# A change to a kernel

A Trainium2 kernel in raw Bass. Each change is traced through the code before it is run; then its result is given, and at the end why.

## The inputs

From the reference program:

~~~python
kernel_name = 'mk_conv_preact_d1_conv_nchw256_r4_664ca6'
_drawn_inputs = setup_inputs
def setup_inputs(seed: int=0):
    np.random.seed(seed)
    _w = jnp.asarray
    def _rec_inputs():
        import jax
        import jax.numpy as jnp
        _gk = jax.random.key(seed)
        x = -0.0003929 + 0.9999 * jax.random.normal(jax.random.fold_in(_gk, 1), (16, 64, 16, 16), jnp.float32)
        return x
    x = _rec_inputs()
    def _L0_conv_setup():
        import jax, jax.numpy as jnp
        import numpy as np
        HEADS = 8
        DIM_HEAD = 16
        DIM = 64
        HIDDEN = HEADS * DIM_HEAD
        EPS = 1e-05
        def group_norm(x, w, b, groups, eps=EPS):
            B, C, H, W = x.shape
            xg = x.reshape(B, groups, C // groups, H, W)
            mu = xg.mean(axis=(2, 3, 4), keepdims=True)
            var = xg.var(axis=(2, 3, 4), keepdims=True)
            xg = (xg - mu) * jax.lax.rsqrt(var + eps)
            x = xg.reshape(B, C, H, W)
            return x * w[None, :, None, None] + b[None, :, None, None]
        key = jax.random.key(seed)
        ks = jax.random.split(key, 4)
        B, H, W = (16, 16, 16)
        x = jax.random.normal(ks[0], (B, DIM, H, W), dtype=jnp.float32)
        qkv_w = jax.random.normal(ks[1], (3 * HIDDEN, DIM), dtype=jnp.float32) * 0.02
        qkv_b = jnp.zeros((3 * HIDDEN,), dtype=jnp.float32)
        out_w = jax.random.normal(ks[2], (DIM, HIDDEN), dtype=jnp.float32) * 0.02
        out_b = jnp.zeros((DIM,), dtype=jnp.float32)
        gn1_w = jnp.ones((DIM,), dtype=jnp.float32)
        gn1_b = jnp.zeros((DIM,), dtype=jnp.float32)
        gn2_w = jnp.ones((DIM,), dtype=jnp.float32)
        gn2_b = jnp.zeros((DIM,), dtype=jnp.float32)
        return {'x': x, 'gn1_w': gn1_w, 'gn1_b': gn1_b, 'qkv_w': qkv_w, 'qkv_b': qkv_b, 'out_w': out_w, 'out_b': out_b, 'gn2_w': gn2_w, 'gn2_b': gn2_b}
    _L0_conv_all = _L0_conv_setup()
    _L0_conv_in = {k: v for k, v in _L0_conv_all.items() if k in ('gn1_w', 'gn1_b', 'qkv_w', 'qkv_b', 'out_w', 'out_b', 'gn2_w', 'gn2_b')}
    del _L0_conv_all
    return {'x': x, 'L0_conv_gn1_w': _L0_conv_in['gn1_w'], 'L0_conv_gn1_b': _L0_conv_in['gn1_b'], 'L0_conv_qkv_w': _L0_conv_in['qkv_w'], 'L0_conv_qkv_b': _L0_conv_in['qkv_b'], 'L0_conv_out_w': _L0_conv_in['out_w'], 'L0_conv_out_b': _L0_conv_in['out_b'], 'L0_conv_gn2_w': _L0_conv_in['gn2_w'], 'L0_conv_gn2_b': _L0_conv_in['gn2_b']}
def setup_inputs(seed=0):
    import zlib
    import numpy as np
    out = dict(_drawn_inputs(seed))
    spreads = {'L0_conv_gn1_w': (1.0, 0.6),
     'L0_conv_gn1_b': (0.0, 0.507),
     'L0_conv_qkv_b': (0.0, 0.1),
     'L0_conv_out_b': (0.0, 0.1),
     'L0_conv_gn2_w': (1.0, 0.2),
     'L0_conv_gn2_b': (0.0, 0.1)}
    factors = {'L0_conv_qkv_w': 3.233}
    for name, (base, spread) in spreads.items():
        noise = np.random.default_rng([zlib.crc32(name.encode()), seed]).standard_normal(out[name].shape)
        drawn = base * np.exp(spread * noise) if base else spread * noise
        out[name] = jnp.asarray(drawn.astype(out[name].dtype))
    for name, factor in factors.items():
        out[name] = (out[name] * factor).astype(out[name].dtype)
    return out
~~~

## The kernel

This version passes the check below. Parts that the changes do not touch are left out, as marked.

~~~python
import numpy as np
import concourse.bass as bass
import concourse.mybir as mybir
from contextlib import ExitStack
F32 = mybir.dt.float32
F32R = mybir.dt.float32r
ALU = mybir.AluOpType
ACT = mybir.ActivationFunctionType
AX = mybir.AxisListType
IMAGES, CHANNELS, SIDE = 16, 64, 16
PIX = SIDE * SIDE
HEADS, DIM = 8, 16
HIDDEN = HEADS * DIM
PAIRS = IMAGES // 2
P = 2 * CHANNELS
CHUNKS = PIX // 128
BLOCKS = 2 * CHUNKS
GROUPS = 32
GROUP_CH = CHANNELS // GROUPS
EPS = 1e-5
QSCALE = DIM ** -0.5
GROUPED = ((0, 1), (1, 2), (2, 4), (4, 8))
DMA = 16
GN1_W, GN1_B, OUT_B, GN2_W, GN2_B, LOW_ROW, PARAMS = range(7)
TILE = 64
TILES = HIDDEN // TILE
CENTER, AVG_IMAGE, MATRICES = slice(0, P), slice(P, 2 * P), 2 * P + TILE
HEAD_MASK = slice(2 * P, 2 * P + TILE)
Q, KV = slice(0, HIDDEN), slice(HIDDEN, 3 * HIDDEN)
FOLDS = CHANNELS + 1
IMAGE_SIZE = CHANNELS * PIX
EARLY = 2
WARM = (7, 3, 2, 3)
def attention_kernel(nc, x, params, weights, b_qkv, matrices, out):
    ctx = ExitStack()
    with ctx:
        def sb(name, shape, dt=F32):
            return ctx.enter_context(nc.sbuf_tensor(name, shape, dt))
        def sem(name):
            return ctx.enter_context(nc.semaphore(name))
        def bank(name, shape):
            return ctx.enter_context(nc.psum_tensor(name, shape, F32))
        x_sb = sb("x_sb", [P, PAIRS, PIX])
        par_avg = sb("par_avg", [P, PARAMS + P])
        par, avg_group = par_avg[:, 0:PARAMS], par_avg[:, PARAMS:PARAMS + P]
        mats = sb("mats", [P, MATRICES])
        w_all = sb("w_all", [P, 3 * HIDDEN + FOLDS])
        w_f, wo_sb = w_all[:, 0:3 * HIDDEN], w_all[:, 3 * HIDDEN:]
        brow = sb("brow", [P, 3 * HIDDEN])
        bhigh = sb("bhigh", [P, 3 * HIDDEN], F32R)
        bsplit = sb("bsplit", [P, 3 * HIDDEN], F32R)
        ones = sb("ones", [P, 512], F32R)
        scales = sb("scales", [P, 512], F32R)
        xstat = sb("xstat", [P, PAIRS, 6])
        xmv = sb("xmv", [P, PAIRS, 2])
        dev = sb("dev", [P, PAIRS])
        dev2 = sb("dev2", [P, PAIRS])
        gvar = sb("gvar", [P, PAIRS])
        minus_mean_x = sb("minus_mean_x", [P, PAIRS])
        scaled_mean = sb("scaled_mean", [P, PAIRS])
        pow_in = sb("pow_in", [P, 2, PAIRS])
        rstd = sb("rstd", [P, 2, PAIRS])
        minus_half = sb("minus_half", [P, PAIRS])
        coef_a = sb("coef_a", [P, PAIRS])
        mean_a = sb("mean_a", [P, PAIRS])
        coef_b = sb("coef_b", [P, PAIRS])
# ... lines 67 to 84 left out
        obc = sb("obc", [P, 1])
# ... lines 86 to 93 left out
        res = sb("res", [P, PAIRS, PIX])
        kv_ps = [bank(f"kv_ps{u}", [128, 2, CHUNKS, 2, HEADS, DIM]) for u in range(2)]
        q_ps = bank("q_ps", [128, 2, 2, PIX])
        o_ps = [bank(f"o_ps{u}", [128, 512]) for u in range(2)]
        MEAN, VAR = PIX + 2 * TILE, PIX + 2 * TILE + 1
        AVG, OBC = 512 - 2 * PAIRS, 512 - 2 * PAIRS - 1
        gavg_banks = (o_ps[0], o_ps[1]) * 2
        x_in = [sem(f"x_in{n}") for n in range(len(GROUPED))]
        par_in, mats_in, w_in, b_in = (sem(n) for n in ("par_in", "mats_in", "w_in", "b_in"))
        half_ready, b_zero, ones_ready, scales_ready = sem("half_ready"), sem("b_zero"), sem("ones_ready"), sem("scales_ready")
        w_ready, bhigh_ready, b_ready = sem("w_ready"), sem("bhigh_ready"), sem("b_ready")
        wsum_step, wsum_ready = sem("wsum_step"), sem("wsum_ready")
        obc_ready = sem("obc_ready")
        xstat_ready, xmv_ready, gavg_done = sem("xstat_ready"), sem("xmv_ready"), sem("gavg_done")
        dev_ready, dev2_ready, gvar_ready = sem("dev_ready"), sem("dev2_ready"), sem("gvar_ready")
        mean_x_ready, scaled_ready = sem("mean_x_ready"), sem("scaled_ready")
        pow_ready, rstd_ready, mean_a_ready = sem("pow_ready"), sem("rstd_ready"), sem("mean_a_ready")
        pow0_ready, rstd0_ready, mean_r_ready = sem("pow0_ready"), sem("rstd0_ready"), sem("mean_r_ready")
        coef_ready, rest_ready = sem("coef_ready"), sem("rest_ready")
# ... lines 113 to 126 left out
        def rows(image):
            return slice(image * CHANNELS, (image + 1) * CHANNELS)
        def folded(image):
            return slice(image * FOLDS, (image + 1) * FOLDS)
        def context_of(r):
            return o_ps[r][:, PIX:PIX + 2 * TILE].rearrange("p (i d) -> p i d", i=2)
        def there(p):
            return 0 <= p < PAIRS
        def wait(eng, semaphore, value):
            if value > 0:
                eng.wait_ge(semaphore, value)
        def group_of(p):
            return next(g for g, (a, b) in enumerate(GROUPED) if p < b)
        def of(tensor, p):
            return tensor[:, p:p + 1]
        block = ctx.enter_context(nc.Block())
        @block.sync
        def _(sp):
            x_pair = x.rearrange("(p b) c n -> p (b c) n", b=2)
            o_pair = out.rearrange("(p b) c n -> p (b c) n", b=2)
            for n, (a, b) in enumerate(GROUPED):
                sp.dma_start(x_sb[:, a:b, :], x_pair[a:b].rearrange("p c n -> c p n")).then_inc(x_in[n], DMA)
            for p in range(PAIRS):
                sp.wait_ge(res_ready, p + 1)
                sp.dma_start(o_pair[p], res[:, p, :]).then_inc(stored, DMA)
            sp.wait_ge(stored, DMA * PAIRS)
        @block.gpsimd
        def _(pool):
            nc.gpsimd.memset(minus_half[:], -0.5).then_inc(half_ready, 1)
            nc.gpsimd.memset(scales[:].bitcast(F32), QSCALE).then_inc(scales_ready, 1)
            def group_rstd(g):
                a, b = GROUPED[g]
                pool.wait_ge(pow_ready, g + 1)
                nc.gpsimd.tensor_tensor(rstd[:, 1, a:b], pow_in[:, 1, a:b], minus_half[:, a:b],
                                        ALU.pow).then_inc(rstd_ready, 1)
            def residual_rstd():
                pool.wait_ge(pow0_ready, 1)
                nc.gpsimd.tensor_tensor(rstd[:, 0, :], pow_in[:, 0, :], minus_half[:],
                                        ALU.pow).then_inc(rstd0_ready, 1)
            def key_sums(p):
                if not 0 <= p < PAIRS - 1:
                    return
                r = p % 2
                pool.wait_ge(kexp_ready, p + 1)
                wait(pool, tree_step, 3 * p)
                e = ek[:, r, :].rearrange("p (g d) -> p g d", d=DIM)
                nc.gpsimd.tensor_tensor(tree[:], e[:, :, 0:8], e[:, :, 8:16], ALU.add).then_inc(tree_step, 1)
                pool.wait_ge(tree_step, 3 * p + 1)
                nc.gpsimd.tensor_tensor(tree2[:], tree[:, :, 0:4], tree[:, :, 4:8],
                                        ALU.add).then_inc(tree_step, 1)
                pool.wait_ge(tree_step, 3 * p + 2)
                wait(pool, ksum_ready, p)
                nc.gpsimd.tensor_tensor(tree3[:], tree2[:, :, 0:2], tree2[:, :, 2:4],
                                        ALU.add).then_inc(tree_step, 1)
                pool.wait_ge(tree_step, 3 * p + 3)
                wait(pool, rks_ready, p - 1)
                nc.gpsimd.tensor_tensor(ks[:, r, :], tree3[:, :, 0], tree3[:, :, 1],
                                        ALU.add).then_inc(ksum_ready, 1)
            def gn2_scale(p):
                if not there(p):
                    return
                r = p % 2
                pool.wait_ge(ve_ready, p + 1)
                wait(pool, coef_o_ready, p - 1)
                nc.gpsimd.tensor_tensor(orstd[:, r:r + 1], ve[:, r:r + 1], minus_half[:, 0:1],
                                        ALU.pow).then_inc(gn2_ready, 1)
            def residual(p):
                if not there(p):
                    return
                pool.wait_ge(rest_ready, 1)
                nc.gpsimd.tensor_scalar(skip[:, p, :], x_sb[:, p, :], of(coef_p, p), of(rest0, p),
                                        ALU.mult, ALU.add).then_inc(skip_ready, 1)
            pool.wait_ge(half_ready, 1)
            group_rstd(0)
            group_rstd(1)
            key_sums(0)
            group_rstd(2)
            key_sums(1)
            group_rstd(3)
            residual_rstd()
            key_sums(2)
            for i in range(3, PAIRS):
                residual(i - 3)
                gn2_scale(i - 3)
                key_sums(i)
            residual(PAIRS - 3)
            gn2_scale(PAIRS - 3)
            residual(PAIRS - 2)
            residual(PAIRS - 1)
            gn2_scale(PAIRS - 2)
            gn2_scale(PAIRS - 1)
        @block.scalar
        def _(act):
            act.dma_start(par_avg[:], params).then_inc(par_in, DMA)
            act.dma_start(w_all[:, 0:3 * HIDDEN + CHANNELS], weights).then_inc(w_in, DMA)
            act.wait_ge(b_zero, 1)
            act.dma_start(brow[0:97:32, :], b_qkv).then_inc(b_in, DMA)
            act.dma_start(mats[:], matrices).then_inc(mats_in, DMA)
            act.preload_act_table(ACT.Exp)
            def bias_high():
                act.wait_ge(b_in, DMA)
                nc.scalar.activation(bhigh[:], brow[:], ACT.Copy).then_inc(bhigh_ready, 1)
            def affine(p):
                if not EARLY <= p < PAIRS:
                    return
                act.wait_ge(coef_ready, group_of(p) + 1)
                for image in range(2):
                    wait(act, kv_done[image], p - 1)
                    wait(act, q_done[image], p - 1)
                nc.scalar.activation(xn[:, p % 2, :], x_sb[:, p, :], ACT.Identity, bias=of(coef_b, p),
                                     scale=of(coef_a, p)).then_inc(xn_ready[p % 2], 1)
            def key_exp(p):
                if not there(p):
                    return
                r = p % 2
                act.wait_ge(ksub_ready, p + 1)
                nc.scalar.activation(ek[:, r, :], ek[:, r, :], ACT.Exp).then_inc(kexp_ready, 1)
            def query_exp(p):
                if not there(p):
                    return
                r = p % 2
                act.wait_ge(qmax_ready, p + 1)
                wait(act, out_done, p - 1)
                wait(act, rq_ready, p - 1)
                for image in range(2):
                    last = nc.scalar.activation(eq[:, r, image, :], q_ps[:, image, 0, :], ACT.Exp,
                                                bias=nqmax[:, r, image:image + 1],
                                                accum_out=qs[:, r, image:image + 1])
                last.then_inc(qexp_ready, 1)
            def fold_copy(p):
                if not there(p):
                    return
                r = p % 2
                act.wait_ge(fold_done, 2 * TILES * (p + 1))
                act.wait_ge(rq_ready, p + 1)
                wait(act, out_done, p - 1)
                for image in range(2):
                    last = nc.scalar.activation(fold[:, r, image, :], o_ps[r][:, folded(image)],
                                                ACT.Copy, scale=rq[:, r, image:image + 1])
                last.then_inc(fold_ready, 1)
            def squares(p):
                if not there(p):
                    return
                r = p % 2
                act.wait_ge(out_done, p + 1)
                act.wait_ge(nb_ready, p + 1)
                wait(act, var_done, p - 1)
                nc.scalar.activation(osq[:], o_ps[r][:, 0:PIX], ACT.Square, bias=of(nb, r),
                                     accum_out=of(ssq, r)).then_inc(ssq_ready, 1)
            def centred(p):
                if not there(p):
                    return
                r = p % 2
                wait(act, res_ready, p - 1)
                nc.scalar.activation(oc[:, r, :], o_ps[r][:, 0:PIX], ACT.Identity,
                                     bias=of(nb, r)).then_inc(oc_ready, 1)
            bias_high()
            key_exp(0)
# ... lines 285 to 296 left out
            squares(PAIRS - 1)
            centred(PAIRS - 1)
        @block.tensor
        def _(pe):
            def warm_up(count, to):
                for n in range(count):
                    nc.tensor.matmul(to, ones[:, 0:128], ones[:], start=True, stop=True,
                                     skip_group_check=True)
            def group_average(g):
                a, b = GROUPED[g]
                pe.wait_ge(xmv_ready, g + 1)
                wait(pe, pow_ready, g - 1)
                ins = nc.tensor.matmul(gavg_banks[g][:, AVG:AVG + 2 * (b - a)], avg_group,
                                       xmv[:, a:b, :], start=True, stop=True, skip_group_check=True)
                if g == 2:
                    pe.wait_ge(mats_in, DMA)
                    ins = nc.tensor.matmul(gavg_banks[g][:, OBC:OBC + 1], mats[:, CENTER],
                                           par[:, OUT_B:OUT_B + 1], start=True, stop=True,
                                           skip_group_check=True)
                ins.then_inc(gavg_done, 1)
            def first_bias():
                pe.wait_ge(b_in, DMA)
                for image in range(2):
                    one = slice(image * CHANNELS, image * CHANNELS + 32)
                    nc.tensor.matmul(kv_ps[0][:, image, :, :, :, :], ones[one, 0:128].bitcast(F32),
                                     brow[one, KV].unsqueeze(1).broadcast_to([32, CHUNKS, 2 * HIDDEN]),
                                     start=True, stop=False, skip_group_check=True)
            def bias(p):
                r = p % 2
                wait(pe, vs_ready, p - 1)
                pe.wait_ge(b_ready, 1)
                for image in range(2):
                    nc.tensor.matmul(kv_ps[r][:, image, :, :, :, :], ones[rows(image), 0:128],
                                     bsplit[rows(image), KV].unsqueeze(1).broadcast_to(
                                         [CHANNELS, CHUNKS, 2 * HIDDEN]),
                                     start=True, stop=False, skip_group_check=True)
            def keys_values(p):
                if not there(p):
                    return
                r = p % 2
                pe.wait_ge(xn_ready[r], p // 2 + 1)
                for chunk in range(CHUNKS):
                    for image in range(2):
                        ins = nc.tensor.matmul(kv_ps[r][:, image, chunk, :, :, :],
                                               xn[rows(image), r, chunk * 128:(chunk + 1) * 128],
                                               w_f[rows(image), KV], start=False, stop=(chunk == CHUNKS - 1),
                                               skip_group_check=True)
                        if chunk == CHUNKS - 1:
                            ins.then_inc(kv_done[image], 1)
            def queries(p):
                if not there(p):
                    return
                r = p % 2
                wait(pe, qexp_ready, p)
                pe.wait_ge(b_ready, 1)
                pe.wait_ge(w_ready, 1)
                pe.wait_ge(scales_ready, 1)
                for image in range(2):
                    nc.tensor.matmul(q_ps[:, image, 0, :], bsplit[rows(image), Q], scales[rows(image), 0:PIX],
                                     start=True, stop=False, skip_group_check=True)
                for image in range(2):
                    nc.tensor.matmul(q_ps[:, image, 0, :], w_f[rows(image), Q], xn[rows(image), r, :],
                                     start=False, stop=True, skip_group_check=True).then_inc(q_done[image], 1)
            def context(p):
                if not there(p):
                    return
                r = p % 2
                pe.wait_ge(vs_ready, p + 1)
                wait(pe, ve_ready, p - 1)
                if p < 2:
                    pe.wait_ge(pow_ready, p + 3)
                    pe.wait_ge(obc_ready, 1)
                for image in range(2):
                    for chunk in range(CHUNKS):
                        for t in range(TILES):
                            part = slice(t * TILE, (t + 1) * TILE)
                            blk = (image * CHUNKS + chunk) * HIDDEN
                            cols = slice(blk + t * TILE, blk + (t + 1) * TILE)
                            ins = nc.tensor.matmul(context_of(r)[part, image, :], vs[:, r, cols], ek[:, r, cols],
                                                   start=(image == 0 and chunk == 0), stop=(chunk == CHUNKS - 1),
                                                   skip_group_check=True)
                            if image == 1 and chunk == CHUNKS - 1:
                                ins.then_inc(ctx_done, 1)
            def folds(p):
                if not there(p):
                    return
                pe.wait_ge(ctxm_ready, p + 1)
                wait(pe, wsum_ready, 1)
                for image in range(2):
                    for t in range(TILES):
                        part = slice(t * TILE, (t + 1) * TILE)
                        nc.tensor.matmul(o_ps[p % 2][part, folded(image)], ctxm[part, image, :], wo_sb[part, :],
                                         start=(image == 0), stop=True,
                                         skip_group_check=True).then_inc(fold_done, 1)
            def means(p):
                if not there(p):
                    return
                r = p % 2
                pe.wait_ge(fold_ready, p + 1)
                for image in range(2):
                    nc.tensor.matmul(o_ps[r][rows(image), MEAN:MEAN + 1],
                                           qs[:, r, image:image + 1].broadcast_to([HIDDEN, CHANNELS]),
                                           fold[:, r, image, CHANNELS:FOLDS], start=True, stop=True,
                                           skip_group_check=True)
            def outputs(p):
                if not there(p):
                    return
                r = p % 2
                pe.wait_ge(fold_ready, p + 1)
                pe.wait_ge(qexp_ready, p + 1)
                for image in range(2):
                    ins = nc.tensor.matmul(o_ps[r][rows(image), 0:PIX], fold[:, r, image, 0:CHANNELS],
                                           eq[:, r, image, :], start=True, stop=True, skip_group_check=True)
                ins.then_inc(out_done, 1)
            def variance(p):
                if not there(p):
                    return
                r = p % 2
                pe.wait_ge(ssq_ready, p + 1)
                pe.wait_ge(oc_ready, p + 1)
                nc.tensor.matmul(o_ps[r][:, VAR:VAR + 1], mats[:, AVG_IMAGE], of(ssq, r),
                                 start=True, stop=True, skip_group_check=True).then_inc(var_done, 1)
            early = kv_ps[1][:, 0, :, :, :, :]
            pe.wait_ge(ones_ready, 1)
            warm_up(WARM[0], early)
            pe.wait_ge(par_in, DMA)
            group_average(0)
            first_bias()
            warm_up(WARM[1], early)
            group_average(1)
            pe.wait_ge(w_in, DMA)
            keys_values(0)
            queries(0)
            warm_up(WARM[2], early)
            bias(1)
            keys_values(1)
            warm_up(WARM[3], o_ps[1][:])
            group_average(2)
            for i in range(1, PAIRS + 1):
                if i < PAIRS:
                    queries(i)
                if i == 2:
                    group_average(3)
                folds(i - 2)
                means(i - 2)
                outputs(i - 2)
                if i + 1 < PAIRS:
                    bias(i + 1)
                    keys_values(i + 1)
                variance(i - 2)
                context(i - 1)
            folds(PAIRS - 1)
            means(PAIRS - 1)
            outputs(PAIRS - 1)
            variance(PAIRS - 1)
        @block.vector
        def _(dve):
            nc.vector.memset(ones[:].bitcast(F32), 1.0).then_inc(ones_ready, 1)
            nc.vector.memset(brow[:], 0.0).then_inc(b_zero, 1)
            def raw_stats(p):
                dve.wait_ge(x_in[group_of(p)], DMA)
                nc.vector.bn_stats(xstat[:, p, :], x_sb[:, p, :]).then_inc(xstat_ready, 1)
            def channel_moments(g):
                a, b = GROUPED[g]
                for p in range(a, b):
                    dve.wait_ge(xstat_ready, p + 1)
                    ins = nc.vector.bn_aggr(xmv[:, p, :], xstat[:, p, :])
                ins.then_inc(xmv_ready, 1)
            def group_variance(g):
                a, b = GROUPED[g]
                avg = gavg_banks[g][:, AVG:AVG + 2 * (b - a)].rearrange("p (a t) -> p a t", t=2)
                dve.wait_ge(gavg_done, g + 1)
                nc.vector.tensor_tensor(dev[:, a:b], xmv[:, a:b, 0], avg[:, :, 0],
                                        ALU.subtract).then_inc(dev_ready, 1)
                nc.vector.tensor_scalar(minus_mean_x[:, a:b], avg[:, :, 0], -1.0, None,
                                        ALU.mult).then_inc(mean_x_ready, 1)
                dve.wait_ge(dev_ready, g + 1)
                nc.vector.tensor_tensor(dev2[:, a:b], dev[:, a:b], dev[:, a:b],
                                        ALU.mult).then_inc(dev2_ready, 1)
                dve.wait_ge(mean_x_ready, g + 1)
                dve.wait_ge(par_in, DMA)
                nc.vector.tensor_scalar(scaled_mean[:, a:b], minus_mean_x[:, a:b], par[:, GN1_W:GN1_W + 1],
                                        None, ALU.mult).then_inc(scaled_ready, 1)
                dve.wait_ge(dev2_ready, g + 1)
                nc.vector.tensor_tensor(gvar[:, a:b], dev2[:, a:b], avg[:, :, 1],
                                        ALU.add).then_inc(gvar_ready, 1)
                dve.wait_ge(gvar_ready, g + 1)
                nc.vector.tensor_scalar(pow_in[:, 1, a:b], gvar[:, a:b], 1.0 + EPS, EPS * EPS,
                                        ALU.mult, ALU.add).then_inc(pow_ready, 1)
            def group_coefficients(g):
                a, b = GROUPED[g]
                dve.wait_ge(rstd_ready, g + 1)
                dve.wait_ge(scaled_ready, g + 1)
                nc.vector.tensor_tensor(mean_a[:, a:b], rstd[:, 1, a:b], scaled_mean[:, a:b],
                                        ALU.mult).then_inc(mean_a_ready, 1)
                nc.vector.tensor_scalar(coef_a[:, a:b], rstd[:, 1, a:b], par[:, GN1_W:GN1_W + 1], None,
                                        ALU.mult)
                dve.wait_ge(mean_a_ready, g + 1)
                nc.vector.tensor_scalar(coef_b[:, a:b], mean_a[:, a:b], par[:, GN1_B:GN1_B + 1], None,
                                        ALU.add).then_inc(coef_ready, 1)
            def residual_variance():
                nc.vector.tensor_scalar(pow_in[:, 0, :], gvar[:], EPS, None, ALU.add).then_inc(pow0_ready, 1)
            def residual_coefficients():
                dve.wait_ge(rstd0_ready, 1)
                nc.vector.tensor_tensor(mean_r[:], rstd[:, 0, :], minus_mean_x[:],
                                        ALU.mult).then_inc(mean_r_ready, 1)
                nc.vector.tensor_scalar(coef_p[:], rstd[:, 0, :], 1.0, None, ALU.add)
                dve.wait_ge(mean_r_ready, 1)
                nc.vector.tensor_scalar(rest0[:], mean_r[:], par[:, GN2_B:GN2_B + 1], None,
                                        ALU.add).then_inc(rest_ready, 1)
            def affine(p):
                dve.wait_ge(coef_ready, group_of(p) + 1)
                nc.vector.tensor_scalar(xn[:, p, :], x_sb[:, p, :], of(coef_a, p), of(coef_b, p), ALU.mult,
                                        ALU.add).then_inc(xn_ready[p], 1)
            def prepare_weights():
                dve.wait_ge(w_in, DMA)
                nc.vector.tensor_scalar(w_f[:, Q], w_f[:, Q], QSCALE, None, ALU.mult).then_inc(w_ready, 1)
            def sum_output_weights():
                nc.vector.tensor_reduce(wo_sb[:, CHANNELS:FOLDS], wo_sb[:, 0:CHANNELS], AX.X,
                                        ALU.add).then_inc(wsum_step, 1)
            def mean_output_weights():
                dve.wait_ge(wsum_step, 1)
                nc.vector.tensor_scalar(wo_sb[:, CHANNELS:FOLDS], wo_sb[:, CHANNELS:FOLDS], 1.0 / IMAGE_SIZE,
                                        None, ALU.mult).then_inc(wsum_ready, 1)
            def prepare_bias():
                dve.wait_ge(bhigh_ready, 1)
                nc.vector.scalar_tensor_tensor(out=bsplit[:], in0=bhigh[:].bitcast(F32),
                                               scalar=par[:, LOW_ROW:LOW_ROW + 1], in1=brow[:],
                                               op0=ALU.mult, op1=ALU.add).then_inc(b_ready, 1)
            def spread(t):
                return t.rearrange("p (b g) -> p b g", b=BLOCKS).unsqueeze(3).broadcast_to(
                    [128, BLOCKS, HEADS, DIM])
            def per_head(t):
                return t.rearrange("p (b g d) -> p b g d", b=BLOCKS, g=HEADS)
            def half_of(p, n):
                return kv_ps[p % 2][:].rearrange("p i c t g d -> p (i c) t g d")[:, :, n, :, :]
            def key_max(p):
                if not there(p):
                    return
                for image in range(2):
                    dve.wait_ge(kv_done[image], p + 1)
                wait(dve, ksub_ready, p)
                nc.vector.tensor_reduce(kmx[:], half_of(p, 0), AX.X, ALU.max).then_inc(kmax_ready, 1)
            def key_shift(p):
                if not there(p):
                    return
                r = p % 2
                dve.wait_ge(kmax_ready, p + 1)
                wait(dve, ctx_done, TILES * (p - 1))
                nc.vector.tensor_tensor(per_head(ek[:, r, :]), half_of(p, 0), spread(kmx[:]),
                                        ALU.subtract).then_inc(ksub_ready, 1)
            def query_max(p):
                if not there(p):
                    return
                for image in range(2):
                    dve.wait_ge(q_done[image], p + 1)
                wait(dve, qexp_ready, p - 1)
                nc.vector.tensor_reduce(nqmax[:, p % 2, :], q_ps[:, :, 0, :], AX.X, ALU.max,
                                        negate=True).then_inc(qmax_ready, 1)
            def key_norm(p):
                if not there(p):
                    return
                dve.wait_ge(ksum_ready, p + 1)
                wait(dve, vs_ready, p)
                nc.vector.reciprocal(rks[:], ks[:, p % 2, :]).then_inc(rks_ready, 1)
            def last_key_sums():
                p = PAIRS - 1
                dve.wait_ge(kexp_ready, p + 1)
                dve.wait_ge(rks_ready, p - 1)
                nc.vector.tensor_reduce(ks[:, p % 2, :], ek[:, p % 2, :].rearrange("p (g d) -> p g d", d=DIM),
                                        AX.X, ALU.add).then_inc(ksum_ready, 1)
            def scale_values(p):
                if not there(p):
                    return
                r = p % 2
                dve.wait_ge(rks_ready, p + 1)
                wait(dve, ctx_done, TILES * (p - 1))
                nc.vector.tensor_tensor(per_head(vs[:, r, :]), half_of(p, 1), spread(rks[:]),
                                        ALU.mult).then_inc(vs_ready, 1)
            def mask_context(p):
                if not there(p):
                    return
                r = p % 2
                dve.wait_ge(qexp_ready, p + 1)
                wait(dve, fold_ready, p - 1)
                nc.vector.reciprocal(rq[:, r, :], qs[:, r, :]).then_inc(rq_ready, 1)
                dve.wait_ge(ctx_done, TILES * (p + 1))
                wait(dve, fold_done, 2 * TILES * p)
                nc.vector.tensor_tensor(ctxm[:], context_of(r),
                                        mats[:, HEAD_MASK].unsqueeze(1).broadcast_to([P, 2, TILE]),
                                        ALU.mult).then_inc(ctxm_ready, 1)
            def output_bias():
                dve.wait_ge(gavg_done, 3)
                nc.vector.tensor_copy(obc[:], gavg_banks[2][:, OBC:OBC + 1]).then_inc(obc_ready, 1)
            def minus_mean(p):
                if not there(p):
                    return
                r = p % 2
                wait(dve, obc_ready, 1)
                dve.wait_ge(out_done, p + 1)
                wait(dve, oc_ready, p - 1)
                nc.vector.tensor_tensor(of(nb, r), obc[:], o_ps[r][:, MEAN:MEAN + 1],
                                        ALU.subtract).then_inc(nb_ready, 1)
            def variance_eps(p):
                if not there(p):
                    return
                r = p % 2
                dve.wait_ge(var_done, p + 1)
                wait(dve, gn2_ready, p - 1)
                nc.vector.tensor_scalar(of(ve, r), o_ps[r][:, VAR:VAR + 1], 1.0 / PIX, EPS, ALU.mult,
                                        ALU.add).then_inc(ve_ready, 1)
            def output_scale(p):
                if not there(p):
                    return
                r = p % 2
                dve.wait_ge(gn2_ready, p + 1)
                nc.vector.tensor_scalar(of(coef_o, r), of(orstd, r), par[:, GN2_W:GN2_W + 1], None,
                                        ALU.mult).then_inc(coef_o_ready, 1)
            def finish(p):
                if not there(p):
                    return
                r = p % 2
                dve.wait_ge(coef_o_ready, p + 1)
                dve.wait_ge(oc_ready, p + 1)
                dve.wait_ge(skip_ready, p + 1)
                nc.vector.scalar_tensor_tensor(out=res[:, p, :], in0=oc[:, r, :], scalar=of(coef_o, r),
                                               in1=skip[:, p, :], op0=ALU.mult,
                                               op1=ALU.add).then_inc(res_ready, 1)
            raw_stats(0)
            channel_moments(0)
            group_variance(0)
            raw_stats(1)
            channel_moments(1)
            group_coefficients(0)
            affine(0)
            group_variance(1)
            prepare_weights()
            prepare_bias()
            key_max(0)
            group_coefficients(1)
            affine(1)
            key_shift(0)
            query_max(0)
            raw_stats(2)
            raw_stats(3)
            channel_moments(2)
            key_max(1)
            group_variance(2)
            output_bias()
            key_shift(1)
            key_norm(0)
            group_coefficients(2)
            scale_values(0)
            query_max(1)
            sum_output_weights()
            for p in range(4, PAIRS):
                raw_stats(p)
            channel_moments(3)
            mean_output_weights()
            for i in range(2, PAIRS):
                key_max(i)
                if i == 2:
                    group_variance(3)
                    residual_variance()
                variance_eps(i - 3)
                mask_context(i - 2)
                key_shift(i)
                key_norm(i - 1)
                scale_values(i - 1)
                if i == 2:
                    group_coefficients(3)
                minus_mean(i - 2)
                query_max(i)
                if i == 2:
                    residual_coefficients()
                if i < PAIRS - 1:
                    output_scale(i - 3)
                    finish(i - 3)
            last_key_sums()
            variance_eps(PAIRS - 3)
            key_norm(PAIRS - 1)
            scale_values(PAIRS - 1)
            mask_context(PAIRS - 2)
            output_scale(PAIRS - 4)
            finish(PAIRS - 4)
            minus_mean(PAIRS - 2)
            mask_context(PAIRS - 1)
            output_scale(PAIRS - 3)
            finish(PAIRS - 3)
            variance_eps(PAIRS - 2)
            minus_mean(PAIRS - 1)
            output_scale(PAIRS - 2)
            finish(PAIRS - 2)
# ... lines 690 to 692 left out
def kernel(**inputs):
# ... lines 694 to 701 left out
    image = (c[:, None] // CHANNELS == c[None, :] // CHANNELS) / CHANNELS
# ... lines 703 to 712 left out
    args = [nc.dram_tensor(n + "_dram", a.shape, mybir.dt.from_np(a.dtype), kind="ExternalInput").ap()
            for n, a in data.items()]
    out = nc.dram_tensor("out_dram", (IMAGES, CHANNELS, PIX), F32, kind="ExternalOutput").ap()
# ... lines 716 to 719 left out
~~~

## The check

Each version is built for the chip and then run in the instruction-level simulator with its race detector on. The run must end, and the outputs must be finite and agree with the reference within bounds. A version can fail by a data race, a semaphore race, a deadlock, NaN or inf, wrong values, a read of memory that it has not written, or a refusal by the build. The simulator fills memory that was never written with NaN and refuses most reads of bytes that still belong to an earlier tile. The race detector takes semaphore waits and drains, with what follows from them, as order. Queue order serves between TensorE's matmuls and transposes, except in the row-tile case below; on another engine it does not order a compute instruction's write after an earlier compute instruction's read, whatever the distance. It also counts as data races, when nothing orders them, two engines on one PSUM bank and 32-partition quadrant, reads included; two matmuls from different row tiles of one tiling mode into one bank and quadrant; and two Pool instructions in which different Q7 cores both read or both write the same 16 partitions, the cores being counted from each operand's start partition. A wait on an engine's compute instruction covers its earlier compute instructions. Most reads of SBUF or PSUM bytes last written under another tensor's name are refused, padding included.

## Change 1, to the kernel above

~~~diff
--- before.py
+++ after.py
@@ -19,7 +19,8 @@
 GROUP_CH = CHANNELS // GROUPS
 EPS = 1e-5
 QSCALE = DIM ** -0.5
-GROUPED = ((0, 1), (1, 2), (2, 4), (4, 8))
+GROUPED = ((0, 1), (1, 4), (4, 8))
+LAST = len(GROUPED) - 1
 DMA = 16
 GN1_W, GN1_B, OUT_B, GN2_W, GN2_B, LOW_ROW, PARAMS = range(7)
 TILE = 64
@@ -30,7 +31,7 @@
 FOLDS = CHANNELS + 1
 IMAGE_SIZE = CHANNELS * PIX
 EARLY = 2
-WARM = (7, 3, 2, 3)
+WARM = (7, 4, 7, 4)
 def attention_kernel(nc, x, params, weights, b_qkv, matrices, out):
     ctx = ExitStack()
     with ctx:
@@ -49,8 +50,8 @@
         brow = sb("brow", [P, 3 * HIDDEN])
         bhigh = sb("bhigh", [P, 3 * HIDDEN], F32R)
         bsplit = sb("bsplit", [P, 3 * HIDDEN], F32R)
-        ones = sb("ones", [P, 512], F32R)
-        scales = sb("scales", [P, 512], F32R)
+        ones = sb("ones", [P, 128], F32R)
+        scales = sb("scales", [P, PIX], F32R)
         xstat = sb("xstat", [P, PAIRS, 6])
         xmv = sb("xmv", [P, PAIRS, 2])
         dev = sb("dev", [P, PAIRS])
@@ -97,7 +98,7 @@
         o_ps = [bank(f"o_ps{u}", [128, 512]) for u in range(2)]
         MEAN, VAR = PIX + 2 * TILE, PIX + 2 * TILE + 1
         AVG, OBC = 512 - 2 * PAIRS, 512 - 2 * PAIRS - 1
-        gavg_banks = (o_ps[0], o_ps[1]) * 2
+        gavg_banks = (o_ps[0], o_ps[1], o_ps[1])
         x_in = [sem(f"x_in{n}") for n in range(len(GROUPED))]
         par_in, mats_in, w_in, b_in = (sem(n) for n in ("par_in", "mats_in", "w_in", "b_in"))
         half_ready, b_zero, ones_ready, scales_ready = sem("half_ready"), sem("b_zero"), sem("ones_ready"), sem("scales_ready")
@@ -146,12 +147,15 @@
             o_pair = out.rearrange("(p b) c n -> p (b c) n", b=2)
             for n, (a, b) in enumerate(GROUPED):
                 sp.dma_start(x_sb[:, a:b, :], x_pair[a:b].rearrange("p c n -> c p n")).then_inc(x_in[n], DMA)
+                if n == 0:
+                    sp.dma_start(w_all[:, 0:3 * HIDDEN + CHANNELS], weights).then_inc(w_in, DMA)
             for p in range(PAIRS):
                 sp.wait_ge(res_ready, p + 1)
                 sp.dma_start(o_pair[p], res[:, p, :]).then_inc(stored, DMA)
             sp.wait_ge(stored, DMA * PAIRS)
         @block.gpsimd
         def _(pool):
+            nc.gpsimd.memset(brow[:], 0.0).then_inc(b_zero, 1)
             nc.gpsimd.memset(minus_half[:], -0.5).then_inc(half_ready, 1)
             nc.gpsimd.memset(scales[:].bitcast(F32), QSCALE).then_inc(scales_ready, 1)
             def group_rstd(g):
@@ -200,17 +204,16 @@
             group_rstd(0)
             group_rstd(1)
             key_sums(0)
+            key_sums(1)
+            key_sums(2)
             group_rstd(2)
-            key_sums(1)
-            group_rstd(3)
             residual_rstd()
-            key_sums(2)
             for i in range(3, PAIRS):
-                residual(i - 3)
                 gn2_scale(i - 3)
                 key_sums(i)
+                residual(i - 3)
+            gn2_scale(PAIRS - 3)
             residual(PAIRS - 3)
-            gn2_scale(PAIRS - 3)
             residual(PAIRS - 2)
             residual(PAIRS - 1)
             gn2_scale(PAIRS - 2)
@@ -218,7 +221,6 @@
         @block.scalar
         def _(act):
             act.dma_start(par_avg[:], params).then_inc(par_in, DMA)
-            act.dma_start(w_all[:, 0:3 * HIDDEN + CHANNELS], weights).then_inc(w_in, DMA)
             act.wait_ge(b_zero, 1)
             act.dma_start(brow[0:97:32, :], b_qkv).then_inc(b_in, DMA)
             act.dma_start(mats[:], matrices).then_inc(mats_in, DMA)
@@ -300,33 +302,28 @@
         def _(pe):
             def warm_up(count, to):
                 for n in range(count):
-                    nc.tensor.matmul(to, ones[:, 0:128], ones[:], start=True, stop=True,
-                                     skip_group_check=True)
+                    nc.tensor.matmul(to, ones[:], ones[:].unsqueeze(1).broadcast_to([P, 4, 128]),
+                                     start=True, stop=True, skip_group_check=True)
             def group_average(g):
                 a, b = GROUPED[g]
                 pe.wait_ge(xmv_ready, g + 1)
-                wait(pe, pow_ready, g - 1)
+                if g == 2:
+                    pe.wait_ge(pow_ready, 2)
+                    pe.wait_ge(obc_ready, 1)
                 ins = nc.tensor.matmul(gavg_banks[g][:, AVG:AVG + 2 * (b - a)], avg_group,
                                        xmv[:, a:b, :], start=True, stop=True, skip_group_check=True)
-                if g == 2:
+                if g == 1:
                     pe.wait_ge(mats_in, DMA)
                     ins = nc.tensor.matmul(gavg_banks[g][:, OBC:OBC + 1], mats[:, CENTER],
                                            par[:, OUT_B:OUT_B + 1], start=True, stop=True,
                                            skip_group_check=True)
                 ins.then_inc(gavg_done, 1)
-            def first_bias():
-                pe.wait_ge(b_in, DMA)
-                for image in range(2):
-                    one = slice(image * CHANNELS, image * CHANNELS + 32)
-                    nc.tensor.matmul(kv_ps[0][:, image, :, :, :, :], ones[one, 0:128].bitcast(F32),
-                                     brow[one, KV].unsqueeze(1).broadcast_to([32, CHUNKS, 2 * HIDDEN]),
-                                     start=True, stop=False, skip_group_check=True)
             def bias(p):
                 r = p % 2
                 wait(pe, vs_ready, p - 1)
                 pe.wait_ge(b_ready, 1)
                 for image in range(2):
-                    nc.tensor.matmul(kv_ps[r][:, image, :, :, :, :], ones[rows(image), 0:128],
+                    nc.tensor.matmul(kv_ps[r][:, image, :, :, :, :], ones[rows(image), :],
                                      bsplit[rows(image), KV].unsqueeze(1).broadcast_to(
                                          [CHANNELS, CHUNKS, 2 * HIDDEN]),
                                      start=True, stop=False, skip_group_check=True)
@@ -364,8 +361,7 @@
                 pe.wait_ge(vs_ready, p + 1)
                 wait(pe, ve_ready, p - 1)
                 if p < 2:
-                    pe.wait_ge(pow_ready, p + 3)
-                    pe.wait_ge(obc_ready, 1)
+                    pe.wait_ge(pow_ready, 2 * p + 1)
                 for image in range(2):
                     for chunk in range(CHUNKS):
                         for t in range(TILES):
@@ -421,29 +417,29 @@
             warm_up(WARM[0], early)
             pe.wait_ge(par_in, DMA)
             group_average(0)
-            first_bias()
             warm_up(WARM[1], early)
-            group_average(1)
+            bias(0)
             pe.wait_ge(w_in, DMA)
             keys_values(0)
+            group_average(1)
             queries(0)
             warm_up(WARM[2], early)
             bias(1)
             keys_values(1)
-            warm_up(WARM[3], o_ps[1][:])
-            group_average(2)
+            queries(1)
+            warm_up(WARM[3], o_ps[0][:])
             for i in range(1, PAIRS + 1):
-                if i < PAIRS:
+                folds(i - 2)
+                if 2 <= i < PAIRS:
                     queries(i)
-                if i == 2:
-                    group_average(3)
-                folds(i - 2)
                 means(i - 2)
                 outputs(i - 2)
                 if i + 1 < PAIRS:
                     bias(i + 1)
                     keys_values(i + 1)
                 variance(i - 2)
+                if i == 1:
+                    group_average(2)
                 context(i - 1)
             folds(PAIRS - 1)
             means(PAIRS - 1)
@@ -452,7 +448,6 @@
         @block.vector
         def _(dve):
             nc.vector.memset(ones[:].bitcast(F32), 1.0).then_inc(ones_ready, 1)
-            nc.vector.memset(brow[:], 0.0).then_inc(b_zero, 1)
             def raw_stats(p):
                 dve.wait_ge(x_in[group_of(p)], DMA)
                 nc.vector.bn_stats(xstat[:, p, :], x_sb[:, p, :]).then_inc(xstat_ready, 1)
@@ -471,29 +466,40 @@
                 nc.vector.tensor_scalar(minus_mean_x[:, a:b], avg[:, :, 0], -1.0, None,
                                         ALU.mult).then_inc(mean_x_ready, 1)
                 dve.wait_ge(dev_ready, g + 1)
-                nc.vector.tensor_tensor(dev2[:, a:b], dev[:, a:b], dev[:, a:b],
-                                        ALU.mult).then_inc(dev2_ready, 1)
+                if b - a == 1:
+                    nc.vector.tensor_scalar(gvar[:, a:b], dev[:, a:b], dev[:, a:b], avg[:, 0, 1:2], ALU.mult,
+                                            ALU.add).then_inc(gvar_ready, 1)
+                else:
+                    nc.vector.tensor_tensor(dev2[:, a:b], dev[:, a:b], dev[:, a:b],
+                                            ALU.mult).then_inc(dev2_ready, 1)
+                    dve.wait_ge(dev2_ready, g)
+                    nc.vector.tensor_tensor(gvar[:, a:b], dev2[:, a:b], avg[:, :, 1],
+                                            ALU.add).then_inc(gvar_ready, 1)
+                dve.wait_ge(gvar_ready, g + 1)
+                nc.vector.tensor_scalar(pow_in[:, 1, a:b], gvar[:, a:b], 1.0 + EPS, EPS * EPS,
+                                        ALU.mult, ALU.add).then_inc(pow_ready, 1)
                 dve.wait_ge(mean_x_ready, g + 1)
                 dve.wait_ge(par_in, DMA)
                 nc.vector.tensor_scalar(scaled_mean[:, a:b], minus_mean_x[:, a:b], par[:, GN1_W:GN1_W + 1],
                                         None, ALU.mult).then_inc(scaled_ready, 1)
-                dve.wait_ge(dev2_ready, g + 1)
-                nc.vector.tensor_tensor(gvar[:, a:b], dev2[:, a:b], avg[:, :, 1],
-                                        ALU.add).then_inc(gvar_ready, 1)
-                dve.wait_ge(gvar_ready, g + 1)
-                nc.vector.tensor_scalar(pow_in[:, 1, a:b], gvar[:, a:b], 1.0 + EPS, EPS * EPS,
-                                        ALU.mult, ALU.add).then_inc(pow_ready, 1)
             def group_coefficients(g):
                 a, b = GROUPED[g]
                 dve.wait_ge(rstd_ready, g + 1)
                 dve.wait_ge(scaled_ready, g + 1)
-                nc.vector.tensor_tensor(mean_a[:, a:b], rstd[:, 1, a:b], scaled_mean[:, a:b],
-                                        ALU.mult).then_inc(mean_a_ready, 1)
-                nc.vector.tensor_scalar(coef_a[:, a:b], rstd[:, 1, a:b], par[:, GN1_W:GN1_W + 1], None,
-                                        ALU.mult)
-                dve.wait_ge(mean_a_ready, g + 1)
-                nc.vector.tensor_scalar(coef_b[:, a:b], mean_a[:, a:b], par[:, GN1_B:GN1_B + 1], None,
-                                        ALU.add).then_inc(coef_ready, 1)
+                if b - a == 1:
+                    nc.vector.tensor_scalar(coef_a[:, a:b], rstd[:, 1, a:b], par[:, GN1_W:GN1_W + 1], None,
+                                            ALU.mult)
+                    nc.vector.tensor_scalar(coef_b[:, a:b], rstd[:, 1, a:b], scaled_mean[:, a:b],
+                                            par[:, GN1_B:GN1_B + 1], ALU.mult,
+                                            ALU.add).then_inc(coef_ready, 1)
+                else:
+                    nc.vector.tensor_tensor(mean_a[:, a:b], rstd[:, 1, a:b], scaled_mean[:, a:b],
+                                            ALU.mult).then_inc(mean_a_ready, 1)
+                    nc.vector.tensor_scalar(coef_a[:, a:b], rstd[:, 1, a:b], par[:, GN1_W:GN1_W + 1], None,
+                                            ALU.mult)
+                    dve.wait_ge(mean_a_ready, g)
+                    nc.vector.tensor_scalar(coef_b[:, a:b], mean_a[:, a:b], par[:, GN1_B:GN1_B + 1], None,
+                                            ALU.add).then_inc(coef_ready, 1)
             def residual_variance():
                 nc.vector.tensor_scalar(pow_in[:, 0, :], gvar[:], EPS, None, ALU.add).then_inc(pow0_ready, 1)
             def residual_coefficients():
@@ -573,21 +579,25 @@
                 wait(dve, ctx_done, TILES * (p - 1))
                 nc.vector.tensor_tensor(per_head(vs[:, r, :]), half_of(p, 1), spread(rks[:]),
                                         ALU.mult).then_inc(vs_ready, 1)
-            def mask_context(p):
+            def query_norm(p):
                 if not there(p):
                     return
                 r = p % 2
                 dve.wait_ge(qexp_ready, p + 1)
                 wait(dve, fold_ready, p - 1)
                 nc.vector.reciprocal(rq[:, r, :], qs[:, r, :]).then_inc(rq_ready, 1)
+            def mask_context(p):
+                if not there(p):
+                    return
+                r = p % 2
                 dve.wait_ge(ctx_done, TILES * (p + 1))
                 wait(dve, fold_done, 2 * TILES * p)
                 nc.vector.tensor_tensor(ctxm[:], context_of(r),
                                         mats[:, HEAD_MASK].unsqueeze(1).broadcast_to([P, 2, TILE]),
                                         ALU.mult).then_inc(ctxm_ready, 1)
             def output_bias():
-                dve.wait_ge(gavg_done, 3)
-                nc.vector.tensor_copy(obc[:], gavg_banks[2][:, OBC:OBC + 1]).then_inc(obc_ready, 1)
+                dve.wait_ge(gavg_done, 2)
+                nc.vector.tensor_copy(obc[:], gavg_banks[1][:, OBC:OBC + 1]).then_inc(obc_ready, 1)
             def minus_mean(p):
                 if not there(p):
                     return
@@ -625,49 +635,48 @@
             raw_stats(0)
             channel_moments(0)
             group_variance(0)
-            raw_stats(1)
-            channel_moments(1)
+            prepare_bias()
             group_coefficients(0)
             affine(0)
+            for p in range(1, 4):
+                raw_stats(p)
+            channel_moments(1)
+            prepare_weights()
+            key_max(0)
             group_variance(1)
-            prepare_weights()
-            prepare_bias()
-            key_max(0)
+            key_shift(0)
             group_coefficients(1)
             affine(1)
-            key_shift(0)
             query_max(0)
-            raw_stats(2)
-            raw_stats(3)
-            channel_moments(2)
+            output_bias()
+            sum_output_weights()
+            raw_stats(4)
+            mean_output_weights()
             key_max(1)
-            group_variance(2)
-            output_bias()
             key_shift(1)
             key_norm(0)
-            group_coefficients(2)
             scale_values(0)
             query_max(1)
-            sum_output_weights()
-            for p in range(4, PAIRS):
+            for p in range(5, PAIRS):
                 raw_stats(p)
-            channel_moments(3)
-            mean_output_weights()
+            channel_moments(2)
+            query_norm(0)
             for i in range(2, PAIRS):
                 key_max(i)
-                if i == 2:
-                    group_variance(3)
-                    residual_variance()
                 variance_eps(i - 3)
                 mask_context(i - 2)
+                if i == 3:
+                    group_coefficients(2)
                 key_shift(i)
                 key_norm(i - 1)
                 scale_values(i - 1)
-                if i == 2:
-                    group_coefficients(3)
                 minus_mean(i - 2)
                 query_max(i)
+                query_norm(i - 1)
                 if i == 2:
+                    group_variance(2)
+                    residual_variance()
+                if i == 3:
                     residual_coefficients()
                 if i < PAIRS - 1:
                     output_scale(i - 3)
@@ -680,6 +689,7 @@
             output_scale(PAIRS - 4)
             finish(PAIRS - 4)
             minus_mean(PAIRS - 2)
+            query_norm(PAIRS - 1)
             mask_context(PAIRS - 1)
             output_scale(PAIRS - 3)
             finish(PAIRS - 3)
~~~

### Trace

1. The diff in order.
- `GROUPED` goes from four groups to three: pair 0, pairs 1–3, pairs 4–7. `LAST` is added, and `WARM` changes.
- `ones` shrinks to 128 columns and `scales` to 256.
- `gavg_banks` becomes o_ps[0], o_ps[1], o_ps[1].
- SP now loads `w_all`. Pool now zeroes `brow`.
- Pool order: key_sums(1) and key_sums(2) precede group_rstd(2), and residual follows key_sums.
- PE: warm-ups broadcast `ones`. OBC moves to group 1. `first_bias` gives way to `bias(0)`. Order and the context wait change. Warm-up 3 targets o_ps[0].
- DVE: one-pair forms in group_variance and group_coefficients, `query_norm` split from `mask_context`, a new order.

2. Group counters. `dev2_ready` and `mean_a_ready` rise only for g=1 and g=2, to 1 and 2, and the waits ask for `g`, so 1 and 2. `gvar_ready` rises in both branches, and its wait is g+1. `pow_ready` ends at 3. `xstat_ready` still rises in pair order 0..7, so channel_moments(1) waits for 2, 3, 4 and channel_moments(2) for 5 to 8. The counts agree.

3. One-pair form: `tensor_scalar(gvar, dev, dev, avg[:, 0, 1:2], mult, add)`. This gives dev² plus the averaged variance, as before. Both scalars are fp32 [P,1]; one lies in PSUM. The Trainium skill's PSUM page limits VectorE to one PSUM tensor input and exempts pointer scalars. `dev_ready` is awaited first. `coef_b` becomes rstd·scaled_mean + GN1_B, with `scaled_ready` awaited before it. `coef_a` has no increment of its own, but the following `coef_ready` increment covers it. The operands and values hold.

4. Operand producers. `brow` is zeroed by Pool, `b_zero` gates ACT's DMA, `b_in` gates `bias_high`, and `bhigh_ready` gates `prepare_bias`. `par` is covered because group_variance(0) waited on `par_in` first. `bias(0)` waits for `b_ready`; its vs wait is for -1 and is skipped. It uses the same 64-row form as bias(1), with image 0 and image 1 in different banks. `w_all` keeps `w_in`. DVE waits on it in prepare_weights, before sum_output_weights. PE waits on it before keys_values(0). Folds wait on `wsum_ready`. The shortened `ones` supplies 4×128=512 moving columns by broadcast, and `scales[rows, 0:PIX]` is its full 256 columns. No unwritten byte is read.

5. Does warm-up 3 collide with group 0's reads in o_ps[0]? It follows keys_values(1), which waits for `xn_ready[1]`=1. That increment comes from DVE affine(1), long after group_variance(0). The reads are closed. context(0) also waits `pow_ready`≥1. Warm-ups 1 and 2 use kv_ps[1] image 0, which no engine reads before bias(1).

6. Can group_average(2) overwrite group 1 or OBC in o_ps[1]? It waits `pow_ready`≥2 and `obc_ready`≥1. The minus_mean_x and gvar reads precede that pow increment on DVE, and the OBC copy gives obc_ready. Its output is columns 496–503, while OBC is 495. The next PE write to o_ps[1] is context(1), which waits 2·1+1=3 on `pow_ready`; group_variance(2)'s reads all precede that. Between them, context(0), folds(0), means(0), outputs(0) and variance(0) use o_ps[0]. The bank is covered.

7. Start-up cycle check. DVE key_max(0) needs keys_values(0), which needs bias(0) and affine(0); both prerequisites are earlier on DVE. group_average(1) follows keys_values(0), and channel_moments(1) comes before key_max(0), so gavg_done=2 is reachable. queries(1) needs qexp_ready=1, which follows query_max(0). query_max(1) is before channel_moments(2), and queries(1) precedes the PE loop. At i=1, bias(2) waits vs_ready=1 from scale_values(0), before channel_moments(2). group_average(2) then gets xmv_ready=3. No cycle here.

8. DVE i=2. mask_context(0) needs context(0), after group_average(2). minus_mean(0) needs out_done=1, through fold_copy(0), whose rq_ready=1 comes from query_norm(0) before the loop. query_max(2) needs queries(2), which already waits qexp_ready=2, so query_norm(1)'s wait adds nothing. Then group_variance(2) sends pow_ready=3; PE context(1) waits for that, and DVE asks for context(1) only at i=3. In the middle, i=5, query_norm(4) waits qexp=5, implied by queries(5), and fold_ready=3. In the tail, query_norm(7) waits qexp=8 and fold_ready=6, then mask_context(7). `rq` reuse is protected by fold_ready.

9. Pool. key_sums(2) waits kexp=3 from key_shift(2) and rks_ready=1; neither needs group_rstd(2). group_coefficients(2) at DVE i=3 gets rstd_ready=3 after group_variance(2). gn2_scale(0) needs variance_eps(0), earlier in i=3. key_sums(3) needs key_shift(3), after group_coefficients(2). residual(0) waits rest_ready from residual_coefficients, before finish(0). At i=7, key_sums(7) returns at once, and residual(4) serves the tail's finish(4). Pool operands start at partition 0 throughout. The order closes.

10. ACT's use of delayed coefficients. affine(2) and affine(3) need coef_ready=2, early enough. affine(4) needs coef_ready=3, now at DVE i=3 after variance_eps(0) and mask_context(1). variance_eps(0) needs squares(0) and centred(0). Could ACT issue affine(4) before those two and stop? Its loop is in lines 285–296, left out. PE first needs affine(4) in keys_values(4) at i=3, after variance(0), so the printed consumers allow the later place. The hidden position is not decided here.

11. Remaining reorders. folds before queries on PE: folds(i-2) needs mask_context(i-2), whose DVE predecessors key_max(i) and variance_eps(i-3) depend on PE iteration i-1. queries touches q_ps only. residual_variance reads gvar after gvar_ready=3 was awaited; residual_coefficients reads minus_mean_x after mean_x_ready=3.

12. Weighing. No fault follows from the printed lines. The riskiest new access is group_average(2) reusing o_ps[1], closed by `pe.wait_ge(pow_ready, 2)` and `pe.wait_ge(obc_ready, 1)`, with context(1) held by `2 * p + 1`. The residual doubt is a deadlock through ACT's unseen affine(4) position. The forecast is a pass.

Verdict before the run: it passes the check (chance of passing: 77 in 100).

### Result

The version passed the check.

## Why change 1 passed

A near version deadlocked:

~~~text
DeadlockException: Deadlock detected!
simulate(): machine quiescent with 6 timeline(s) still parked — deadlock:
  Core 0: PE waits for DVE, DVE waits for PE.
  Core 0: PE is stuck at I-455 (EventSemaphore, just before kernel.py:370): pow_ready (Sem125) is 2 and must be >= 3. DVE I-890 (TensorScalarPtr, kernel.py:478) would add 1, but comes 15 instructions after I-864, where DVE is stuck.
  Core 0: DVE is stuck at I-864 (TensorTensor, kernel.py:594): ctx_done (Sem149) is 0 and must be >= 2. PE I-462 (Matmult, kernel.py:370) would add 1, but comes 7 instructions after I-455, where PE is stuck; 15 more instructions would add to it.
[cut]
~~~

From that version to this one:

~~~diff
--- before.py
+++ after.py
@@ -99,5 +99,5 @@
         MEAN, VAR = PIX + 2 * TILE, PIX + 2 * TILE + 1
         AVG, OBC = 512 - 2 * PAIRS, 512 - 2 * PAIRS - 1
-        gavg_banks = (o_ps[0], o_ps[1], o_ps[0])
+        gavg_banks = (o_ps[0], o_ps[1], o_ps[1])
         x_in = [sem(f"x_in{n}") for n in range(len(GROUPED))]
         par_in, mats_in, w_in, b_in = (sem(n) for n in ("par_in", "mats_in", "w_in", "b_in"))
@@ -308,5 +308,7 @@
                 a, b = GROUPED[g]
                 pe.wait_ge(xmv_ready, g + 1)
-                wait(pe, pow_ready, g - 1)
+                if g == 2:
+                    pe.wait_ge(pow_ready, 2)
+                    pe.wait_ge(obc_ready, 1)
                 ins = nc.tensor.matmul(gavg_banks[g][:, AVG:AVG + 2 * (b - a)], avg_group,
                                        xmv[:, a:b, :], start=True, stop=True, skip_group_check=True)
@@ -360,6 +362,5 @@
                 wait(pe, ve_ready, p - 1)
                 if p < 2:
-                    pe.wait_ge(pow_ready, 3 - p)
-                    pe.wait_ge(obc_ready, 1)
+                    pe.wait_ge(pow_ready, 2 * p + 1)
                 for image in range(2):
                     for chunk in range(CHUNKS):
~~~

The riskiest point is the order between `context(0)` and `group_variance(2)`. DVE runs `mask_context(0)` at i=2, with `dve.wait_ge(ctx_done, TILES * (p + 1))`, so it needs 2. Only later in that trip does it run `group_variance(2)`, which raises `pow_ready` to 3. `context(0)` must therefore never ask for 3. `pe.wait_ge(pow_ready, 2 * p + 1)` asks for 1, already sent by `group_variance(0)`. `context(1)` asks for 3, and DVE first needs `context(1)` in `mask_context(1)` at i=3.

The near version put group 2's averages in `o_ps[0]`, the bank that `context(0)` also writes (at other columns), and waited with `3 - p`, which is 3 for p=0. Its message shows that cycle: PE at I-455 has `pow_ready` 2 and needs 3; DVE at I-864 has `ctx_done` 0 and needs 2, ahead of I-890.

The passing version moves group 2 to `o_ps[1]`. There `group_average(2)` waits for `pow_ready` 2 and `obc_ready` 1, so group 1's averages and the OBC column are read first. `context(1)` then waits for 3, so group 2's reads precede its writes. The deciding rule, from the code and the message, is that a wait must not ask for an increment queued behind an instruction needing the waiter's own output.

On a chip. No chip run of this version is shown, and a pass in the simulator leaves that open.

The trace in hindsight. The forecast was right. Steps 5, 6 and 8 decided it: `context(0)` waits only for `pow_ready` 1, `group_average(2)` waits for the old readers of `o_ps[1]`, and on PE 3 is asked only by `context(1)`, which DVE needs at i=3. Step 10 left ACT's `affine(4)` position open because lines 285–296 are left out; the pass settles that the hidden order does not deadlock in the simulator.

To carry over. When a small reduction's result is parked in a PSUM bank that a later matmul writes, choose a bank whose next writer is not needed by the reader's engine before that read, and trace both engines' queues for the wait guarding it.
